# A change to a kernel

A Trainium2 kernel in raw Bass. Each change is traced through the code before it is run; then its result is given, and at the end why.

## The inputs

From the reference program:

~~~python
kernel_name = 'mk_adaln_d1_jaxref_r4_26d60f'
~~~

The reference program's inputs, by name, type and shape:

~~~text
L0_attn_X: float32 [2, 1024, 512]
L0_attn_W_in: float32 [512, 1536]
L0_attn_b_in: float32 [1536]
L0_attn_W_out: float32 [512, 512]
L0_attn_b_out: float32 [512]
L0_attn_gamma: float32 [512]
L0_attn_beta: float32 [512]
L0_ffn_gate_w: float32 [512, 8]
L0_ffn_w_gate: float32 [8, 512, 352]
L0_ffn_w_up: float32 [8, 512, 352]
L0_ffn_w_down: float32 [8, 352, 512]
L0_ffn_sw_gate: float32 [512, 704]
L0_ffn_sw_up: float32 [512, 704]
L0_ffn_sw_down: float32 [704, 512]
L0_c: float32 [2, 512]
L0_wmod: float32 [512, 3072]
~~~

## The kernel

This version passes the check below. Parts that the changes do not touch are left out, as marked.

~~~python
import numpy as np
import concourse.bass as bass
from concourse import mybir
from contextlib import ExitStack
F32, F32R, I32 = mybir.dt.float32, mybir.dt.float32r, mybir.dt.int32
ALU, ACT, AX = mybir.AluOpType, mybir.ActivationFunctionType, mybir.AxisListType
P = 128
B, S, D = 2, 1024, 512
T = B * S
NT = T // P
NB = NT // B
GT = 4
GN = GT * P
NG = T // GN
DC = D // P
Q4 = P // 4
ROT = D // 2
EPS = 1e-5
E, H, HS = 8, 352, 704
SM = [min(P, HS - P * m) for m in range(-(-HS // P))]
RM = [min(P, H - P * m) for m in range(-(-H // P))]
NS, NR = len(SM), len(RM)
CT = 5
CAP = (CT - 1) * P + P // 2
CR = [min(P, CAP - P * j) for j in range(CT)]
ROUNDS = -(-T // CAP)
MORE = 2 * T // (CAP + 1)
ENTRIES = E + MORE + (E + MORE) % 2
COLS = ENTRIES * CT
PAIRS = 2 * NT
HOTS = 3
HALF = CAP // 2
EW = 2 * DC * H + NR * D
Y_CHUNKS = {8: 0, 10: 1, 12: 2, 14: 3}
MISC = ["sin_a", "cos_a", "s1", "c1", "sin_b", "cos_b", "q0", "q1", "q2", "q3", "mod", "qbias", "a0", "a1"]
BY_VECTOR = ("c1", "mod", "qbias", "a0", "a1")
SLOT_A = {1: ["s1"], 2: ["sin_b"], 3: ["q0"], 4: ["q2"]}
SLOT_B = {0: ["sin_a", "cos_a"], 1: ["c1"], 2: ["cos_b"], 3: ["q1"], 4: ["q3"], 5: ["mod"], 6: ["qbias"], 9: ["a0"]}
def build(nc, X, W_in, b_in, W_out, b_out, gamma, beta, gate_w, w_gate, w_up, w_down,
          sw_gate, sw_up, sw_down, c, wmod, cos_t, sin_t, out):
    def dram(name, shape, dt=F32):
        return nc.dram_tensor(name, shape, dt, kind="Internal").ap()
# ... lines 43 to 46 left out
    with ctx:
        ctx.enter_context(nc.allow_non_contiguous_dma(reason="vectors of a few hundred values"))
        def sem(name):
            return ctx.enter_context(nc.semaphore(name))
        def region(stack):
            return lambda name, shape, dt=F32: stack.enter_context(nc.sbuf_tensor(name, shape, dt))
# ... lines 53 to 89 left out
        UP_LAST, UP_COL = HS, HS + SM[-1]
# ... lines 91 to 96 left out
        bc_sb, bc_cb, bc_g = bc_s, bc_gb, bc_c
# ... lines 98 to 116 left out
        rs = sb("rs", [P, 3, NT])
        nm1 = sb("nm1", [P, NT])
        nm2 = sb("nm2", [P, NT])
        std1 = sb("std1", [P, NT])
# ... lines 121 to 207 left out
        MOD_SLOT = (2, 3, 1, 0)
        bank = [ctx.enter_context(nc.psum_tensor(f"bank{i}", [P, GN], F32)) for i in range(8)]
        T_BANKS, K_BANKS, V_BANKS, W_BANK, MISC_BANK = (0, 1), (2, 4), (3, 5), 6, 7
        M_BANKS, H_BANKS = ((0, 1, 2, 3), (4, 5, 0, 1)), (7, 6)
        Y_BANKS, T2_BANKS, LG_BANK, PART_BANK = (2, 3), (6, 7), 1, 0
        GATE_BANKS, UP_BANKS, DOWN_BANKS, RT_BANKS = (2, 4), (3, 5), (6, 7), (0, 1)
        def gate_banks(g, m):
            return (GATE_BANKS[m % 2], UP_BANKS[m % 2]) if g or m >= DC else (GATE_BANKS[1], UP_BANKS[1])
        def s_down_bank(t):
            return bank[(6, 7, 0)[t % 3] if t < NT - GT else (6, 7)[t % 2]]
# ... lines 218 to 236 left out
        ve1_ready, rs1_ready, x_read = sem("ve1_ready"), sem("rs1_ready"), sem("x_read")
# ... lines 238 to 242 left out
        swq_hi, swq_lo, mk_mm, m32_ready = sem("swq_hi"), sem("swq_lo"), sem("mk_mm"), sem("m32_ready")
        m_hi, m_lo, h_mm, h32_ready = sem("m_hi"), sem("m_lo"), sem("h_mm"), sem("h32_ready")
        bh_hi, bh_ready, st_ready = sem("bh_hi"), sem("bh_ready"), sem("st_ready")
        xh_ready, y_mm, x2_ready = sem("xh_ready"), sem("y_mm"), sem("x2_ready")
        ve3_ready, rs3_ready, h2_ready = sem("ve3_ready"), sem("rs3_ready"), sem("h2_ready")
        x2_out = [sem(f"x2_out{j}") for j in range(GT)]
# ... lines 249 to 269 left out
        TURN_AT = [(0, 0, 1), (0, NS - 1, 0), (0, NS - 1, 1), (1, 0, 2), (1, 0, 3)]
        EW_AT = {0: 0, 1: 1, 3: 2}
        ROWS_AT = [(), (0, 1), (), (2, 3), (), (4,)]
        GB_AT = [(), (), (0,), (), (1, 2), (3,), (4,)]
        EW_PART = [(0, DC * H), (DC * H, 2 * DC * H), (2 * DC * H, EW)]
        def tile_rows(ap, t):
            return ap[t * P:(t + 1) * P, :]
        def tokens(t, part):
            j = t % GT
            return xt[:, t // GT, part, :, j * P:(j + 1) * P]
        def chunked(ap):
            return ap.rearrange("p (k n) -> p k n", k=DC)
        block = ctx.enter_context(nc.Block())
        @block.sync
        def _(sp):
            def load_shared_in(k):
                at, full = slice(k * P, (k + 1) * P), HS - SM[-1]
                sp.dma_start(sgraw[:, k, 0:HS], sw_gate[at, :]).then_inc(sg_in[k], 16)
                sp.dma_start(sgraw[:, k, UP_LAST:UP_COL], sw_up[at, full:HS]).then_inc(sg_in[k], 16)
                sp.dma_start(sgraw[:, k, UP_COL:], sw_up[at, 0:full]).then_inc(sg_in[k], 16)
            def load_shared_down():
                full = (NS - 1) * P
                sp.dma_start(sdraw[:, 0:NS - 1, :], sw_down[0:full, :].rearrange("(k p) n -> p k n", p=P))\
                    .then_inc(sd_in, 16)
                for at in (0, SM[-1]):
                    sp.dma_start(sdraw[at:at + SM[-1], NS - 1, :], sw_down[full:HS, :]).then_inc(sd_in, 16)
            def load_x(n):
                if n >= GT:
                    sp.wait_ge(x_read, n - GT + 1)
                sp.dma_start(xring[:, n % GT, :], tile_rows(X, n % NT)).then_inc(x_in[n % GT], 16)
            def load_mod(k):
                dst = slots[:, MOD_SLOT[k], :]
                sp.dma_start(dst, wmod[k * P:(k + 1) * P, 2 * D:6 * D]).then_inc(mod_in[k], 16)
            def load_square(dst, src, arrives):
                for h in range(2):
                    sp.dma_start(dst[:, 2 * h:2 * h + 2, :],
                                 src[2 * h * P:2 * (h + 1) * P, :].rearrange("(k p) n -> p k n", k=2)).then_inc(arrives, 16)
            def spread_mod(v, dst, arrives):
                sp.dma_start(dst[:, :, :], mod_d[:, v * D:(v + 1) * D].partition_broadcast(P)).then_inc(arrives, 16)
# ... lines 309 to 361 left out
            for k in range(1, DC):
                load_shared_in(k)
            sp.wait_ge(h32_ready, 1)
            spread_mod(1, bc_sb, sb_in)
            for t in range(NT):
                sp.wait_ge(x2_ready, t + 1)
                sp.dma_start(tile_rows(x2_d, t), rows[:, t % GT, :]).then_inc(x2_out[t % GT], 16)
                if t + GT < NT:
                    load_x(NT + t + GT)
                sp.wait_ge(h2_ready, t + 1)
                sp.dma_start(tile_rows(h2_d, t), hx[:, t % GT, :]).then_inc(h2_out[t % GT], 16)
                if t == NB:
                    sp.dma_start(out[T:T + CAP, :], X[0:CAP, :]).then_inc(pad_in, 16)
            for j in range(GT):
# ... lines 376 to 378 left out
            def load_x2(t):
                if t >= 2:
                    sp.wait_ge(s_out[t % 2], 16 * (t // 2))
                sp.wait_ge(x2_out[t % GT], 16 * (t // GT + 1))
                sp.dma_start(xrow[:, t % 2, :], tile_rows(x2_d, t)).then_inc(x2_in[t % 2], 16)
            def store_s(t):
                sp.wait_ge(s_row, t + 1)
                sp.dma_start(tile_rows(out, t), xrow[:, t % 2, :]).then_inc(s_out[t % 2], 16)
                if t + 2 < NT:
                    load_x2(t + 2)
# ... lines 389 to 428 left out
        def _(pool):
            steps = [0]
            def link(ins):
                steps[0] += 1
                ins.then_inc(pool_step, 1)
                pool.wait_ge(pool_step, steps[0])
# ... lines 435 to 441 left out
            def first_power(t):
                pool.wait_ge(ve1_ready, t + 1)
                pool.tensor_tensor(rs[:, 0, t:t + 1], ve[:, 0, t:t + 1], nhalf[:, 0:1], ALU.pow).then_inc(rs1_ready, 1)
            def second_power(t):
                pool.wait_ge(ve2_ready, t + 1)
                link(pool.tensor_tensor(rs[:, 1, t:t + 1], ve[:, 1, t:t + 1], nhalf[:, 0:1], ALU.pow))
                pool.tensor_tensor(nm2[:, t:t + 1], mv2[:, t, 0:1], rs[:, 1, t:t + 1], ALU.mult).then_inc(rs2_ready, 1)
            def token_weight(t):
                pool.wait_ge(v_sq, t + 1)
                link(pool.tensor_tensor(rnm[:, t, :], nrm[:, t, :], nhalf[:, :], ALU.pow))
                pool.tensor_tensor(wtok[:, t:t + 1], rnm[:, t, 0:1], rnm[:, t, 1:2], ALU.mult).then_inc(w_ready, 1)
            def third_power(t):
                pool.wait_ge(ve3_ready, t + 1)
                pool.tensor_tensor(rs[:, 2, t:t + 1], ve[:, 2, t:t + 1], nhalf[:, 0:1], ALU.pow).then_inc(rs3_ready, 1)
            first_power(0)
            first_power(1)
            link(pool.memset(asel[:, :], 0.0))
            link(pool.memset(asel[0:1, 4:5], 0.5))
            link(pool.memset(asel[Q4:Q4 + 1, 0:4], 0.25))
            link(pool.memset(asel[2 * Q4:2 * Q4 + 1, 0:4], 0.25))
            link(pool.memset(asel[2 * Q4:2 * Q4 + 1, 1:3], -0.25))
            link(pool.memset(asel[3 * Q4:3 * Q4 + 1, 0:4], 0.25))
            link(pool.memset(asel[3 * Q4:3 * Q4 + 1, 0:1], -0.25))
            pool.memset(asel[3 * Q4:3 * Q4 + 1, 2:3], -0.25).then_inc(consts, 1)
            pool.wait_ge(consts, 5)
            second_power(0)
            second_power(1)
            first_power(2)
            for t in range(NT):
                if t:
                    token_weight(t - 1)
                if t + 2 < NT:
                    second_power(t + 2)
                if t + 3 < NT:
                    first_power(t + 3)
            token_weight(NT - 1)
            for i, begun in enumerate((added, y_ready, down_mm, r_lo, r_mul)):
                pool.memset(begin[:, i:i + 1], 0.0).then_inc(begun, 1)
            for t in range(NT):
                third_power(t)
            for j in range(GT):
                pool.wait_ge(x2_out[j], 16 * NG)
                pool.wait_ge(h2_out[j], 16 * NG)
            pool.wait_ge(t2_mm, NT)
            pool.wait_ge(parts_mm, NG)
            link(pool.memset(upper[:, :], 1.0))
            pool.affine_select(out=upper[:, :], in_=upper[:, :], compare_op=ALU.is_gt, fill=0.0,
                               base=0, pattern=[[1, P]], channel_multiplier=-1)
            pool.iota(tab[:, :], pattern=[[0, COLS // CT], [P, CT]], base=T + 1, channel_multiplier=1)
            pool.iota(ent[:, 0:E], pattern=[[1, E]], base=0, channel_multiplier=0)
            pool.iota(iota_c[:, :], pattern=[[1, max(P, COLS)]], base=0, channel_multiplier=0,
                      allow_small_or_imprecise_dtypes=True)
            pool.iota(id1[:, :], pattern=[[P, NT]], base=1, channel_multiplier=1,
                      allow_small_or_imprecise_dtypes=True)
            pool.iota(iota8[:, :, :], pattern=[[0, NT], [1, E]], base=-E, channel_multiplier=0,
                      allow_small_or_imprecise_dtypes=True)
            pool.drain().then_inc(tab_ready, 1)
            def gather(w, par):
                pool.tensor_copy(gi[:, par, :], gidx[:, bass.ds(w * CT, CT)]).then_inc(gi_ready, 1)
                pool.wait_ge(gi_ready, w + 1)
                if not isinstance(w, int):
                    pool.wait_ge(rt_mm, CT * (w - 1))
                elif w:
                    pool.wait_ge(s_gu_mm, NS * NG)
                pool.nop(nofuse=True)
                for j in range(CT):
                    pool.indirect_dma_start(out=picked[par][:, j, :], out_offset=None, in_=h2_d,
                                            in_offset=bass.IndirectOffsetOnAxis(ap=gi[:, par, j:j + 1], axis=0))\
                        .then_inc(picked_in[par], 16)
            def scatter(u, par):
                pool.tensor_copy(si[:, par, :], tab[:, bass.ds(u * CT, CT)]).then_inc(si_ready, 1)
                pool.wait_ge(si_ready, u + 1)
                for j in range(CT):
                    pool.wait_ge(y_ready, CT * u + j + 1 + 1)
                    pool.nop(nofuse=True)
                    pool.indirect_dma_start(out=out, out_offset=bass.IndirectOffsetOnAxis(ap=si[0:CR[j], par, j:j + 1], axis=0),
                                            in_=y[0:CR[j], j, :], in_offset=None, compute_op=ALU.add).then_inc(y_out, 16)
                pool.wait_ge(y_out, 16 * CT * (u + 1))
                pool.nop(nofuse=True).then_inc(added, 1)
# ... lines 521 to 539 left out
        def _(act):
            def shared_in_hi(k):
                act.wait_ge(sg_in[k], 48)
                nc.scalar.activation(sgu[:, 0, k, :], sgraw[:, k, :], ACT.Copy).then_inc(sg_hi, 1)
            def shared_down_hi(half):
                act.wait_ge(sd_in, 48)
                at = slice(half * NS // 2, (half + 1) * NS // 2)
                nc.scalar.activation(sd[:, 0, at, :], sdraw[:, at, :], ACT.Copy).then_inc(sd_hi, 1)
            def weights_hi(i):
                act.wait_ge(kv_in[i], 32)
                for k in range(DC):
                    nc.scalar.activation(wkv[:, 0, i, k, :], rawkv[i][:, k, :], ACT.Copy,
                                         scale=gb_col[:, 0, k:k + 1]).then_inc(w_hi, 1)
            def bias_row_hi(i):
                act.wait_ge(bias_mm, i + 1)
                nc.scalar.activation((bk, bv)[i][:, :], bank[(W_BANK, MISC_BANK)[i]][:, :], ACT.Copy).then_inc(bias_hi, 1)
            def normed(t):
                act.wait_ge(rs2_ready, t + 1)
                if t >= 2:
                    act.wait_ge(t_mm, t - 1)
                nc.scalar.activation(hz[:, 2 + t % 2, :], hz[:, t % 2, :], ACT.Identity, bias=nm2[:, t:t + 1],
                                     scale=rs[:, 1, t:t + 1]).then_inc(z_ready, 1)
            def tokens_hi(t):
                act.wait_ge(t_mm, t + 1)
                if t == 2 * GT:
                    act.wait_ge(misc_mm, MISC.index("mod") + 1)
                nc.scalar.activation(tokens(t, 0), chunked(bank[T_BANKS[t % 2]][:, :]), ACT.Copy).then_inc(t_hi, 1)
            def k_row(t):
                act.wait_ge(k_mm, t + 1)
                if t >= 2:
                    act.wait_ge(multiplied, t - 1)
                nc.scalar.activation(ksb[:, t % 2, :], bank[K_BANKS[t % 2]][:, :], ACT.Copy).then_inc(k_copied, 1)
            def k_square(t):
                if t:
                    act.wait_ge(v_sq, t)
                nc.scalar.activation(junk[:, :], bank[K_BANKS[t % 2]][:, :], ACT.Square,
                                     accum_out=nrm[:, t, 0:1]).then_inc(k_sq, 1)
            def v_square(t):
                act.wait_ge(v_mm, t + 1)
                act.wait_ge(k_sq, t + 1)
                act.wait_ge(multiplied, t + 1)
                nc.scalar.activation(junk[:, :], bank[V_BANKS[t % 2]][:, :], ACT.Square,
                                     accum_out=nrm[:, t, 1:2]).then_inc(v_sq, 1)
            def read_misc(name):
# ... lines 584 to 590 left out
                else:
                    half = slice(0, GT) if name[-1] == "a" else slice(GT, NB)
                    src = src.rearrange("p (t f) -> p t f", t=GT)
                    if name[0] == "s":
                        last = nc.scalar.activation(cs[:, half, 0, :], src, ACT.Copy, scale=2.0)
                    else:
                        last = nc.scalar.activation(cs[:, half, 1, :], src, ACT.Identity, bias=ones[:, 0:1], scale=-2.0)
                last.then_inc(misc_read, 1)
            def a_rows(b):
                act.wait_ge(w_mm, NB * (b + 1))
                nc.scalar.activation(arow[:, b, :], bank[W_BANK][:, b * ROT:(b + 1) * ROT], ACT.Copy).then_inc(arow_ready, 1)
            def scaled_q(b, k):
                act.wait_ge(a_ready, b + 1)
                if b:
                    act.wait_ge(mk_mm, k + 1)
                elif k == 0:
                    act.wait_ge(misc_mm, MISC.index("qbias") + 1)
                    act.wait_ge(wo_lo, DC)
                nc.scalar.activation(swq[:, 0, k, :], wqT[:, k, :], ACT.Copy, scale=a_col[:, b, k:k + 1]).then_inc(swq_hi, 1)
            act.wait_ge(c_in, 16 * B)
            nc.scalar.activation(scT[:, :, :], cT[:, :, :], ACT.Silu)
# ... lines 612 to 627 left out
            for t in range(NT):
                if t:
# ... lines 630 to 632 left out
                    v_square(t - 1)
                if t == NB + 1:
                    a_rows(0)
                k_row(t)
                if t + 1 < NT:
                    tokens_hi(t + 1)
                k_square(t)
                for name in SLOT_A.get(t, ()):
                    read_misc(name)
                if t + 2 < NT:
                    normed(t + 2)
                if t in (7, 8):
                    act.wait_ge(wo_in, 32)
                    for k in (2 * (t - 7), 2 * (t - 7) + 1):
                        nc.scalar.activation(wo[:, 0, k, :], rawo[:, k, :], ACT.Copy).then_inc(wo_hi, 1)
                if NB + 2 <= t < NB + 2 + DC:
                    scaled_q(0, t - NB - 2)
            v_square(NT - 1)
            a_rows(1)
            act.wait_ge(w_mm, NT)
            for k in range(DC):
                scaled_q(1, k)
                if k in (1, 2):
                    shared_in_hi(k - 1)
            def m_block_hi(b, i):
                act.wait_ge(m32_ready, DC * b + i + 1)
                nc.scalar.activation(mw[:, b, 0, i, :], m32[:, i, :], ACT.Copy).then_inc(m_hi, 1)
            def x_normed(t):
                n = NT + t
                act.wait_ge(x_in[n % GT], 16 * (n // GT + 1))
                nc.scalar.activation(xring[:, n % GT, :], xring[:, n % GT, :], ACT.Identity, bias=nm1[:, t:t + 1],
                                     scale=rs[:, 0, t:t + 1]).then_inc(xh_ready, 1)
            def tokens2_hi(t):
                g, j = t // GT, t % GT
                act.wait_ge(t2_mm, t + 1)
                if t == 0:
                    act.wait_ge(m_lo, B * DC)
                if g and j == 0:
                    act.wait_ge(parts_mm, g)
                src = chunked(bank[T2_BANKS[t % 2]][:, :])
                nc.scalar.activation(tmp[:, :, j * P:(j + 1) * P], src, ACT.Copy)
                nc.scalar.activation(tokens(t, 0), src, ACT.Copy).then_inc(t2_hi, 1)
            def read_parts(g):
                act.wait_ge(parts_mm, g + 1)
                if g:
                    act.wait_ge(lg_mm, g)
                nc.scalar.activation(turned, bank[PART_BANK][:, 0:P], ACT.Copy).then_inc(parts_read, 1)
            def s_silu_of(g, m):
                n = NS * g + m
                r = SM[m]
                act.wait_ge(s_gu_mm, n + 1)
                if n == 0:
                    act.wait_ge(h2_ready, NB)
                if n >= 3:
                    act.wait_ge(s_lo, n - 2)
                nc.scalar.activation(gbuf[n % 3][0:r, :], bank[gate_banks(g, m)[0]][0:r, :], ACT.Silu).then_inc(s_silu, 1)
            def s_hi_of(g, m):
                n = NS * g + m
                r = SM[m]
                act.wait_ge(s_mul, n + 1)
                if g:
                    act.wait_ge(s_down_mm, GT * g)
                nc.scalar.activation(gtS[0:r, m, 0, :], gbuf[n % 3][0:r, :], ACT.Copy).then_inc(s_hi, 1)
# ... lines 696 to 698 left out
            shared_in_hi(2)
            act.wait_ge(h32_ready, 1)
            nc.scalar.activation(bh[:, :], junk[:, :], ACT.Copy).then_inc(bh_hi, 1)
            act.wait_ge(bh_ready, 1)
            shared_in_hi(3)
            act.wait_ge(st_ready, 1)
            x_normed(0)
            x_normed(1)
# ... lines 707 to 746 left out
            def picked_hi(w, par, steps):
                for s in steps:
                    act.wait_ge(rt_mm, CT * w + s + 1)
                    src = bank[RT_BANKS[(par + s) % 2]]
                    if s < DC:
                        nc.scalar.activation(ht[par][:, 0, s, 0:GN], src[:, :], ACT.Copy).then_inc(rt_hi, 1)
                    else:
                        nc.scalar.activation(ht[par][:, 0, :, GN:CAP], chunked(src[:, :])[:, :, 0:CR[-1]],
                                             ACT.Copy).then_inc(rt_hi, 1)
            def select_gb(u, par, j):
                if j == 0:
                    act.wait_ge(wc_ready, u + 1)
                    act.wait_ge(y_ready, CT * u + 1)
                nc.scalar.activation(gsel[:, j, :], bc_gb[:, 1, :], ACT.Copy, scale=wc[:, par, 1, j:j + 1])\
                    .then_inc(gs_ready, 1)
            def r_silu_of(u, par, c):
                half, m = divmod(c, NR)
                r = RM[m]
                act.wait_ge(gu_mm, 2 * NR * u + c + 1)
                act.wait_ge(r_lo, 2 * NR * u + max(c - 2, 0) + 1)
                nc.scalar.activation(gbuf[c % 3][0:r, 0:HALF], bank[GATE_BANKS[c % 2]][0:r, 0:HALF], ACT.Silu)\
                    .then_inc(r_silu, 1)
            def r_hi_of(u, par, c):
                half, m = divmod(c, NR)
                r = RM[m]
                act.wait_ge(r_mul, 2 * NR * u + c + 1 + 1)
                if c == 0:
                    act.wait_ge(down_mm, CT * u + 1)
                nc.scalar.activation(gtR[0:r, 0, m, half * HALF:(half + 1) * HALF], gbuf[c % 3][0:r, 0:HALF],
                                     ACT.Copy)\
                    .then_inc(r_hi, 1)
# ... lines 778 to 819 left out
        def _(dve):
            steps = [0]
            def link(ins):
                steps[0] += 1
                ins.then_inc(dve_step, 1)
                dve.wait_ge(dve_step, steps[0])
            def shared_in_lo(k):
                dve.wait_ge(sg_hi, k + 1)
                dve.tensor_tensor(sgu[:, 1, k, :], sgraw[:, k, :], sgu[:, 0, k, :].bitcast(F32), ALU.subtract)\
                    .then_inc(sg_lo, 1)
            def shared_down_lo(half):
                dve.wait_ge(sd_hi, half + 1)
                at = slice(half * NS // 2, (half + 1) * NS // 2)
                dve.tensor_tensor(sd[:, 1, at, :], sdraw[:, at, :], sd[:, 0, at, :].bitcast(F32), ALU.subtract)\
                    .then_inc(sd_lo, 1)
                if half:
                    dve.wait_ge(sd_lo, 2)
                    dve.memset(sd[SM[-1]:P, 1, NS - 1, :].bitcast(F32), 0.0).then_inc(sd_lo, 1)
            def statistics(row, mv, ve_col, ready):
                link(dve.bn_stats(st6[:, :], row))
                link(dve.bn_aggr(mv, st6[:, :]))
                dve.tensor_scalar_add(ve_col, mv[:, 1:2], EPS).then_inc(ready, 1)
            def x_statistics(t):
                dve.wait_ge(x_in[t % GT], 16 * (t // GT + 1))
                statistics(xring[:, t % GT, :], mv1[:, t, :], ve[:, 0, t:t + 1], ve1_ready)
            def modulated(t):
                b, row = t // NB, hz[:, t % 2, :]
                dve.wait_ge(rs1_ready, t + 1)
                if t >= 2:
                    dve.wait_ge(z_ready, t - 1)
                if t == 0:
                    dve.wait_ge(s0_ready, 1)
                if t == NB:
                    dve.wait_ge(misc_read, MISC.index("c1") + 1)
                dve.scalar_tensor_tensor(row, xring[:, t % GT, :], mv1[:, t, 0:1], bc_c[:, b, :], ALU.subtract, ALU.mult)\
                    .then_inc(x_read, 1)
                dve.wait_ge(x_read, t + 1)
                link(dve.scalar_tensor_tensor(row, row, rs[:, 0, t:t + 1], bc_s[:, b, :], ALU.mult, ALU.add))
                link(dve.bn_stats(st6[:, :], row))
                link(dve.bn_aggr(mv2[:, t, :], st6[:, :]))
                dve.tensor_scalar_add(ve[:, 1, t:t + 1], mv2[:, t, 1:2], EPS)
                dve.tensor_scalar_mul(mv2[:, t, 0:1], mv2[:, t, 0:1], -1.0).then_inc(ve2_ready, 1)
            def tokens_lo(t):
                dve.wait_ge(t_hi, t + 1)
                dve.tensor_tensor(tokens(t, 1), chunked(bank[T_BANKS[t % 2]][:, :]), tokens(t, 0).bitcast(F32),
                                  ALU.subtract).then_inc(t_lo, 1)
            def weights_lo(i, chunks=range(DC)):
                for k in chunks:
                    dve.wait_ge(w_hi, DC * i + k + 1)
                    dve.scalar_tensor_tensor(wkv[:, 1, i, k, :], rawkv[i][:, k, :], gb_col[:, 0, k:k + 1],
                                             wkv[:, 0, i, k, :].bitcast(F32), ALU.mult, ALU.subtract).then_inc(w_lo, 1)
            def bias_rows(i):
                dve.wait_ge(bias_hi, i + 1)
                dve.scalar_tensor_tensor((bk, bv)[i][:, :], (bk, bv)[i][:, :].bitcast(F32), nodd[:, :],
                                         bank[(W_BANK, MISC_BANK)[i]][:, :], ALU.mult, ALU.add).then_inc(bias_ready, 1)
            def products(t):
                def pairs(a):
                    return a.rearrange("p (f two) -> p f two", two=2)
# ... lines 878 to 886 left out
                if t < GT:
                    dve.wait_ge(misc_read, MISC.index("cos_a") + 1)
                elif t < NB:
                    dve.wait_ge(misc_read, MISC.index("cos_b") + 1)
                def rotary(a):
                    return a.rearrange("p (i f two) -> p i f two", i=2, two=2)
                table = cs[:, t % NB, :, :].unsqueeze(3).to_broadcast([P, 2, P, 2])
                dve.tensor_tensor(rotary(tq[:, t % 2, :]), rotary(prod[:, t % 2, 0:D]), table, ALU.mult)\
                    .then_inc(turned_kv, 1)
            def read_misc(name):
# ... lines 897 to 903 left out
                elif name[0] == "a":
# ... lines 905 to 908 left out
                    link(dve.tensor_copy(qah[:, b, 0, :], q_col[:, 1, :]))
                    dve.tensor_tensor(qah[:, b, 1, :], q_col[:, 1, :], qah[:, b, 0, :].bitcast(F32), ALU.subtract)\
                        .then_inc(a_ready, 1)
                else:
# ... lines 913 to 920 left out
            def wo_lo_part(k):
                dve.wait_ge(wo_hi, k + 1)
                dve.tensor_tensor(wo[:, 1, k, :], rawo[:, k, :], wo[:, 0, k, :].bitcast(F32), ALU.subtract)\
                    .then_inc(wo_lo, 1)
            def scaled_q_lo(b, k):
                dve.wait_ge(swq_hi, DC * b + k + 1)
                dve.scalar_tensor_tensor(swq[:, 1, k, :], wqT[:, k, :], a_col[:, b, k:k + 1],
                                         swq[:, 0, k, :].bitcast(F32), ALU.mult, ALU.subtract).then_inc(swq_lo, 1)
            junk_rows = bc_ga[:, 0, :]
            dve.wait_ge(consts, 1)
# ... lines 931 to 953 left out
            for t in range(NT):
# ... lines 955 to 965 left out
                if t in (8, 9):
                    wo_lo_part(2 * (t - 8))
                    wo_lo_part(2 * (t - 8) + 1)
                if NB + 2 <= t < NB + 2 + DC:
                    scaled_q_lo(0, t - NB - 2)
            products(NT - 1)
            read_misc("a1")
            for k in range(DC):
                scaled_q_lo(1, k)
                if k in (1, 2):
                    shared_in_lo(k - 1)
            def m_block(b, i):
                dve.wait_ge(mk_mm, DC * (b + 1))
                dve.scalar_tensor_tensor(m32[:, i, :], bank[M_BANKS[b][i]][:, :], gb_col[:, 0, i:i + 1], bc_ga[:, b, :],
                                         ALU.mult, ALU.mult).then_inc(m32_ready, 1)
            def m_block_lo(b, i):
                dve.wait_ge(m_hi, DC * b + i + 1)
                dve.tensor_tensor(mw[:, b, 1, i, :], m32[:, i, :], mw[:, b, 0, i, :].bitcast(F32), ALU.subtract)\
                    .then_inc(m_lo, 1)
            def y_bias(b):
                at = slice(0, P) if b == 0 else slice(Q4, 2 * Q4)
                row = junk[at, :]
                dve.wait_ge(h_mm, b + 1)
                link(dve.tensor_tensor(row, bank[H_BANKS[b]][at, :], bout[at, :], ALU.add))
                link(dve.tensor_tensor(row, row, bc_s[at, b, :], ALU.add))
                link(dve.tensor_tensor(row, row, bc_ga[at, b, :], ALU.mult))
            def y_bias_rows():
                dve.wait_ge(bh_hi, 1)
                dve.scalar_tensor_tensor(bh[:, :], bh[:, :].bitcast(F32), nodd[:, :], junk[:, :],
                                         ALU.mult, ALU.add).then_inc(bh_ready, 1)
            def residual_part(t):
                n, b = NT + t, t // NB
                dve.wait_ge(xh_ready, t + 1)
                dve.scalar_tensor_tensor(u[:, t % 2, :], bc_g[:, b, :], std1[:, t:t + 1], xring[:, n % GT, :],
                                         ALU.add, ALU.mult).then_inc(x_read, 1)
            def second_rows(t):
                j = t % GT
                dve.wait_ge(y_mm, t + 1)
                if t >= GT:
                    dve.wait_ge(x2_out[j], 16 * (t // GT))
                dve.wait_ge(x_read, NT + t + 1)
                dve.scalar_tensor_tensor(rows[:, j, :], u[:, t % 2, :], mv1[:, t, 0:1], bank[Y_BANKS[t % 2]][:, :],
                                         ALU.add, ALU.add).then_inc(x2_ready, 1)
                dve.wait_ge(x2_ready, t + 1)
                statistics(rows[:, j, :], mv2[:, t, :], ve[:, 2, t:t + 1], ve3_ready)
            def ffn_rows(t):
                j, b = t % GT, t // NB
                dve.wait_ge(rs3_ready, t + 1)
                if t >= GT:
                    dve.wait_ge(h2_out[j], 16 * (t // GT))
                    dve.wait_ge(t2_mm, t - GT + 1)
                link(dve.scalar_tensor_tensor(hx[:, j, :], rows[:, j, :], mv2[:, t, 0:1], bc_cb[:, b, :],
                                              ALU.subtract, ALU.mult))
                dve.scalar_tensor_tensor(hx[:, j, :], hx[:, j, :], rs[:, 2, t:t + 1], bc_sb[:, b, :],
                                         ALU.mult, ALU.add).then_inc(h2_ready, 1)
            def tokens2_lo(t):
                dve.wait_ge(t2_hi, t + 1)
                dve.tensor_tensor(tokens(t, 1), chunked(bank[T2_BANKS[t % 2]][:, :]), tokens(t, 0).bitcast(F32),
                                  ALU.subtract).then_inc(t2_lo, 1)
            def s_mul_of(g, m):
                n = NS * g + m
                r = SM[m]
                dve.wait_ge(s_silu, n + 1)
                up = bank[gate_banks(g, m)[0]][r:P, :] if r == P // 2 else bank[gate_banks(g, m)[1]][0:r, :]
                dve.tensor_tensor(gbuf[n % 3][0:r, :], gbuf[n % 3][0:r, :], up, ALU.mult)\
                    .then_inc(s_mul, 1)
            def s_lo_of(g, m):
                n = NS * g + m
                r = SM[m]
                dve.wait_ge(s_hi, n + 1)
                to = gtS[:, m, 1, :] if r == P else gtS[r:P, m, 0, :]
                dve.tensor_tensor(to, gbuf[n % 3][0:r, :], gtS[0:r, m, 0, :].bitcast(F32), ALU.subtract)\
                    .then_inc(s_lo, 1)
            dve.wait_ge(ga_in, 16)
            dve.wait_ge(swq_lo, B * DC)
            for i in range(DC):
                m_block(0, i)
            for i in range(DC):
                m_block_lo(0, i)
            shared_in_lo(2)
            dve.wait_ge(bout_in, 16)
            y_bias(0)
            y_bias(1)
            for b in range(B):
                last = dve.tensor_tensor(bc_g[:, b, :], bc_c[:, b, :], bc_ga[:, b, :], ALU.mult)
            last.then_inc(h32_ready, 1)
            dve.scalar_tensor_tensor(nm1[:, :], mv1[:, :, 0], -1.0, rs[:, 0, :], ALU.mult, ALU.mult)
            dve.reciprocal(std1[:, :], rs[:, 0, :]).then_inc(st_ready, 1)
            dve.wait_ge(h32_ready, 1)
            dve.wait_ge(st_ready, 1)
            y_bias_rows()
            shared_in_lo(3)
            dve.wait_ge(mk_mm, B * DC)
            residual_part(0)
            dve.wait_ge(cb_in, 16)
            dve.wait_ge(sb_in, 16)
            for t in range(NT):
                second_rows(t)
                if t + 1 < NT:
                    residual_part(t + 1)
                if t >= 2:
                    tokens2_lo(t - 2)
                if t < 2:
                    m_block(1, 2 * t)
                    m_block(1, 2 * t + 1)
                if t - 1 in Y_CHUNKS:
                    s_lo_of(0, Y_CHUNKS[t - 1])
                ffn_rows(t)
                if t < 2:
                    m_block_lo(1, 2 * t)
                    m_block_lo(1, 2 * t + 1)
                if t in Y_CHUNKS:
                    s_mul_of(0, Y_CHUNKS[t])
            def one_hots(first, n):
                for i in range(first, min(first + n, PAIRS)):
                    k, t, at = i // NT, i % NT, i % HOTS
                    if i >= HOTS:
                        dve.wait_ge(hot_mm, i - HOTS + 1)
                    col = sl[:, k, t, :]
                    dve.tensor_scalar(hot_row[:, at, :], iota_c[:, 0:P], rr[:, k, t, :], None, ALU.is_equal)
                    dve.tensor_scalar(hot_col[:, at, 0, :], iota_c[:, 0:COLS], col, id1[:, t:t + 1], ALU.is_equal, ALU.mult)
                    dve.tensor_scalar(hot_col[:, at, 1, :], iota_c[:, 0:COLS], col, wt_hi[:, k, t, :].bitcast(F32),
                                      ALU.is_equal, ALU.mult)
                    dve.tensor_scalar(hot_col[:, at, 2, :], iota_c[:, 0:COLS], col, wt_lo[:, k, t, :],
                                      ALU.is_equal, ALU.mult).then_inc(hot_ready, 1)
            def shared(g):
                for m in range((DC, 2, 0, 0)[g], NS):
                    s_mul_of(g, m)
                    if m > (DC, 0, 0, 0)[g]:
                        s_lo_of(g, m - 1)
                    if not g and m == DC:
                        tokens2_lo(NT - 2)
                        tokens2_lo(NT - 1)
                        shared_down_lo(0)
                    if g == 1 and m >= 3:
                        (slot_counts, slot_entries, slots)[m - 3]()
                    if g == 2:
                        one_hots(HOTS * (m + 3), HOTS)
# ... lines 1104 to 1108 left out
            def shared_rows(g, tiles=range(GT)):
                b = g // (NG // B)
                for j in tiles:
                    t = GT * g + j
                    dve.wait_ge(s_down_mm, t + 1)
                    link(dve.tensor_tensor(srow[:, t % 2, :], s_down_bank(t)[:, :], bc_gb[:, b, :], ALU.mult))
                    dve.wait_ge(x2_in[t % 2], 16 * (t // 2 + 1))
                    dve.tensor_tensor(xrow[:, t % 2, :], xrow[:, t % 2, :], srow[:, t % 2, :], ALU.add).then_inc(s_row, 1)
            full_e = [P, NT, E]
            def gate_scores():
                dve.wait_ge(lg_mm, NG)
                link(dve.tensor_copy(lg[:, :, :], bank[LG_BANK][:, :].rearrange("p (t e) -> p t e", t=NT)[:, :, 0:E]))
                link(dve.tensor_reduce(mx[:, 0, :, 0], lg[:, :, :], AX.X, ALU.max))
                dve.tensor_tensor(sc[:, :, :], lg[:, :, :], mx[:, 0, :, :].to_broadcast(full_e), ALU.subtract)\
                    .then_inc(lg_ready, 1)
            def highest_score():
                dve.wait_ge(exp_ready, 1)
                dve.wait_ge(tab_ready, 1)
                link(dve.tensor_reduce(mx[:, 0, :, 0], sc[:, :, :], AX.X, ALU.add))
                link(dve.reciprocal(mx[:, 1, :, 0], mx[:, 0, :, 0]))
                link(dve.tensor_tensor(sc[:, :, :], sc[:, :, :], mx[:, 1, :, :].to_broadcast(full_e), ALU.mult))
                top(0)
                link(dve.scalar_tensor_tensor(sc[:, :, :], oh[:, 0, :, :], -2.0, sc[:, :, :], ALU.mult, ALU.add))
            def second_score():
                top(1)
                dve.tensor_tensor(both[:, :, :], oh[:, 0, :, :], oh[:, 1, :, :], ALU.add).then_inc(both_ready, 1)
            def top(k):
                link(dve.tensor_reduce(wt[:, k, :, 0], sc[:, :, :], AX.X, ALU.max))
                link(dve.tensor_tensor(eq[:, :, :], sc[:, :, :], wt[:, k, :, :].to_broadcast(full_e), ALU.is_equal))
                link(dve.tensor_tensor(eq[:, :, :], eq[:, :, :], iota8[:, :, :], ALU.mult))
                link(dve.tensor_reduce(ix[:, k, :, 0], eq[:, :, :], AX.X, ALU.min))
                link(dve.tensor_tensor(oh[:, k, :, :], iota8[:, :, :], ix[:, k, :, :].to_broadcast(full_e), ALU.is_equal))
# ... lines 1141 to 1154 left out
            def slot_entries():
# ... lines 1156 to 1167 left out
                for r in range(2, ENTRIES - E, 2):
                    link(dve.scalar_tensor_tensor(cntf[:, 1:2], until[:, E - 1:E], float(r), cntf[:, 1:2], ALU.is_gt, ALU.add))
                link(dve.tensor_tensor(first, until, more, ALU.subtract))
                link(dve.scalar_tensor_tensor(first, first, -1.0, iota8[:, 0, :], ALU.add, ALU.subtract))
                link(dve.tensor_scalar_add(extra[:, 3 - was, :], until, -float(E)))
                link(dve.tensor_tensor(held[:, :, :], iota8[:, 0:E, :], extra[:, 3 - was, :].unsqueeze(2).to_broadcast([P, E, E]),
# ... lines 1174 to 1178 left out
            def slots():
                first = extra[:, 3, :]
                link(dve.tensor_tensor(upto[:, 0, :, :], upto[:, 1, :, :], upto[:, 0, :, :], ALU.subtract))
                link(dve.tensor_tensor(within[:, :, :], within[:, :, :], upto[:, 0, :, :], ALU.add))
                for k in range(2):
                    link(dve.tensor_tensor(upto[:, 1 + k, :, :], oh[:, k, :, :], within[:, :, :], ALU.mult))
                    link(dve.tensor_reduce(rr[:, k, :, 0], upto[:, 1 + k, :, :], AX.X, ALU.add))
                def flat(a):
                    return a[:, :, :, :].rearrange("p k t o -> p (k t o)")
# ... lines 1188 to 1203 left out
                link(dve.tensor_copy(flat(wt_hi), flat(wt)))
                dve.tensor_tensor(flat(wt_lo), flat(wt), flat(wt_hi).bitcast(F32), ALU.subtract).then_inc(slots_ready, 1)
                dve.wait_ge(slots_ready, 1)
            def columns():
# ... lines 1208 to 1221 left out
            def expert_lo(w, par, q):
                lo, hi = EW_PART[q]
                slot = (par + q) % 2
                dve.wait_ge(ew_hi, 3 * w + q + 1)
                parts = [(P, lo, hi, 0)]
                if q == 2:
                    full = H // P * D
                    parts = [(P, lo, lo + full, 0), (RM[-1], lo + full, hi, full)]
                for r, a, z, at in parts:
                    last = dve.tensor_tensor(ew[par][0:r, 1, a:z], ewst[0:r, slot, at:at + z - a],
                                             ew[par][0:r, 0, a:z].bitcast(F32), ALU.subtract)
                last.then_inc(ew_lo, 1)
            def picked_lo(w, par, steps):
                for s in steps:
                    dve.wait_ge(rt_hi, CT * w + s + 1)
                    src = bank[RT_BANKS[(par + s) % 2]][:, :]
                    at = (slice(s, s + 1), slice(0, GN)) if s < DC else (slice(0, DC), slice(GN, CAP))
                    src = src.rearrange("p (k t) -> p k t", k=1) if s < DC else chunked(src)[:, :, 0:CR[-1]]
                    dve.tensor_tensor(ht[par][:, 1, at[0], at[1]], src, ht[par][:, 0, at[0], at[1]].bitcast(F32),
                                      ALU.subtract).then_inc(rt_lo, 1)
            def turn_columns(w, par):
                dve.tensor_copy(wc[:, par, :, :], w01[:, :, bass.ds(w * CT, CT)]).then_inc(wc_ready, 1)
            def select_gb(u, par, j):
                dve.wait_ge(gs_ready, CT * u + j + 1)
                dve.scalar_tensor_tensor(gsel[:, j, :], bc_gb[:, 0, :], wc[:, par, 0, j:j + 1], gsel[:, j, :],
                                         ALU.mult, ALU.add).then_inc(gsel_ready, 1)
            def r_mul_of(u, c):
                half, m = divmod(c, NR)
                r = RM[m]
                dve.wait_ge(r_silu, 2 * NR * u + c + 1)
                dve.tensor_tensor(gbuf[c % 3][0:r, 0:HALF], gbuf[c % 3][0:r, 0:HALF], bank[UP_BANKS[c % 2]][0:r, 0:HALF], ALU.mult)\
                    .then_inc(r_mul, 1)
            def r_lo_of(u, c):
                half, m = divmod(c, NR)
                r, at = RM[m], slice(half * HALF, (half + 1) * HALF)
                dve.wait_ge(r_hi, 2 * NR * u + c + 1)
                dve.tensor_tensor(gtR[0:r, 1, m, at], gbuf[c % 3][0:r, 0:HALF], gtR[0:r, 0, m, at].bitcast(F32), ALU.subtract)\
                    .then_inc(r_lo, 1)
            def expert_rows(u, j, par):
                dve.wait_ge(down_mm, CT * u + j + 1 + 1)
                dve.wait_ge(gsel_ready, CT * u + j + 1)
                if j == 0:
                    dve.wait_ge(added, u + 1)
                r = CR[j]
                dve.tensor_tensor(y[0:r, j, :], bank[DOWN_BANKS[(par + j) % 2]][0:r, :], gsel[0:r, j, :], ALU.mult)\
                    .then_inc(y_ready, 1)
# ... lines 1268 to 1331 left out
        def _(pe):
            def product3(dst, a, b, first, last):
                nc.tensor.matmul(dst, a[0], b[0], start=first, stop=False)
                nc.tensor.matmul(dst, a[0], b[1], start=False, stop=False)
                return nc.tensor.matmul(dst, a[1], b[0], start=False, stop=last)
            def quarter(ap, k):
                return ap[k * Q4:(k + 1) * Q4, :]
            def first_rows():
                for k in range(DC):
                    pe.wait_ge(early_in[k], 16)
                    for i, to in enumerate((MISC_BANK, W_BANK)):
                        last = nc.tensor.matmul(quarter(bank[to], k), scw[:, k, :, :].rearrange("p b r -> p (b r)"),
                                                early[:, k, i * D:(i + 1) * D], start=True, stop=True)
                        if k == DC - 1:
                            last.then_inc(first_mm, 1)
            def spread_row(to, b, i):
                at = b * Q4 // B
                return nc.tensor.matmul(bank[to][:, :], rowsel[:, at:at + 1].to_broadcast([P, P]), mrow[:, i, :],
                                        start=True, stop=True)
            def bias_row(i):
                to = bank[(W_BANK, MISC_BANK)[i]]
                pe.wait_ge(kv_in[i], 32)
                for k in range(DC):
                    nc.tensor.matmul(quarter(to, k), gb_col[:, 1, k:k + 1].to_broadcast([P, Q4]), rawkv[i][:, k, :],
                                     start=True, stop=k > 0)
                pe.wait_ge(brow_in, 16)
                nc.tensor.matmul(quarter(to, 0), ones[0:1, 0:Q4], brow[:, (1 + i) * D:(2 + i) * D],
                                 start=False, stop=True).then_inc(bias_mm, 1)
            def transposes(t):
                pe.wait_ge(z_ready, t + 1)
                if t >= 2:
                    pe.wait_ge(t_lo, t - 1)
                for k in range(DC):
                    last = nc.tensor.transpose(bank[T_BANKS[t % 2]][:, k * P:(k + 1) * P],
                                               hz[:, 2 + t % 2, k * P:(k + 1) * P], ident[:, :])
                last.then_inc(t_mm, 1)
# ... lines 1368 to 1425 left out
            def q_columns(k, m):
                return rawq[:, k, m:ROT:2] if m < 2 else rawq[:, k, m * P:(m + 1) * P]
            def weighted_sums(t):
                b, at = t // NB, t % 2
                if t == NB:
                    pe.wait_ge(arow_ready, 1)
                pe.wait_ge(turned_kv, t + 1)
                pe.wait_ge(w_ready, t + 1)
                parts = (prod[:, at, D:], prod[:, at, ROT:D], tq[:, at, ROT:], tq[:, at, 0:ROT])
                for k, part in enumerate(parts):
                    last = nc.tensor.matmul(quarter(bank[W_BANK], k)[:, b * ROT:(b + 1) * ROT],
                                            wtok[:, t:t + 1].to_broadcast([P, Q4]), part,
                                            start=t % NB == 0, stop=t % NB == NB - 1)
                last.then_inc(w_mm, 1)
            def m_matmul(b, chunks=range(DC)):
                for k in chunks:
                    pe.wait_ge(swq_lo, DC * b + k + 1)
                    for i in range(DC):
                        if b and k == 0 and i >= 2:
                            pe.wait_ge(m32_ready, i - 1)
                        last = product3(bank[M_BANKS[b][i]][:, :], [swq[:, s, k, i * P:(i + 1) * P] for s in range(2)],
                                        [wo[:, s, k, :] for s in range(2)], k == 0, k == DC - 1)
                    last.then_inc(mk_mm, 1)
            def h_matmul(b):
                pe.wait_ge(a_ready, b + 1)
                for k in range(DC):
                    last = product3(bank[H_BANKS[b]][:, :], [qah[:, b, s, k:k + 1].to_broadcast([P, P]) for s in range(2)],
                                    [wo[:, s, k, :] for s in range(2)], k == 0, k == DC - 1)
                last.then_inc(h_mm, 1)
# ... lines 1455 to 1488 left out
            def shared_gate_up(g, chunks=range(NS)):
                for m in chunks:
# ... lines 1491 to 1499 left out
                    if n == DC:
                        pe.wait_ge(x2_ready, NT)
                    gate, up = gate_banks(g, m)
                    if r == P // 2:
# ... lines 1504 to 1517 left out
            def slot_sums(part):
                for i in range(HOTS * part, min(HOTS * (part + 1), PAIRS)):
                    pe.wait_ge(hot_ready, i + 1)
                    nc.tensor.matmul(bank[LG_BANK][:, 0:3 * COLS], hot_row[:, i % HOTS, :],
                                     hot_col[:, i % HOTS, :, :].rearrange("p i c -> p (i c)"),
                                     start=i == 0, stop=i == PAIRS - 1).then_inc(hot_mm, 1)
# ... lines 1524 to 1590 left out
            def y_matmul(t):
                b, to = t // NB, bank[Y_BANKS[t % 2]][:, :]
                if t >= 2:
                    pe.wait_ge(x2_ready, t - 1)
                if t % NB == 0:
                    pe.wait_ge(m_lo, DC * (b + 1))
                for k in range(DC):
                    product3(to, [tokens(t, s)[:, k, :] for s in range(2)], [mw[:, b, s, k, :] for s in range(2)],
# ... lines 1599 to 1603 left out
            def transposes2(t):
                pe.wait_ge(h2_ready, t + 1)
                if t >= 2:
                    pe.wait_ge(t2_lo, t - 1)
                for k in range(DC):
                    last = nc.tensor.transpose(bank[T2_BANKS[t % 2]][:, k * P:(k + 1) * P],
                                               hx[:, t % GT, k * P:(k + 1) * P], ident[:, :])
                last.then_inc(t2_mm, 1)
            def logit_parts(g):
                pe.wait_ge(t2_hi, GT * (g + 1))
                if g == 0:
                    pe.wait_ge(gw_in, 16)
                    pe.wait_ge(m32_ready, B * DC)
                w = P // GT
                for k in range(DC):
                    for j in range(GT):
                        last = nc.tensor.matmul(bank[PART_BANK][j * w:(j + 1) * w, 0:P], gw[:, k, :],
                                                tmp[:, k, j * P:(j + 1) * P], start=k == 0, stop=k == DC - 1)
                last.then_inc(parts_mm, 1)
            def gate_logits(g):
                pe.wait_ge(parts_read, g + 1)
                nc.tensor.transpose(bank[LG_BANK][:, g * P:(g + 1) * P], turned, ident[:, :]).then_inc(lg_mm, 1)
# ... lines 1626 to 1668 left out
_INS = ['L0_attn_X', 'L0_attn_W_in', 'L0_attn_b_in', 'L0_attn_W_out', 'L0_attn_b_out', 'L0_attn_gamma',
        'L0_attn_beta', 'L0_ffn_gate_w', 'L0_ffn_w_gate', 'L0_ffn_w_up', 'L0_ffn_w_down', 'L0_ffn_sw_gate',
        'L0_ffn_sw_up', 'L0_ffn_sw_down', 'L0_c', 'L0_wmod']
def rotary_tables():
    inv = np.float32(1.0) / np.float32(10000.0) ** (np.arange(0, ROT, 2, dtype=np.float32) / np.float32(ROT))
    angle = (np.arange(S, dtype=np.float32)[:, None] * inv[None, :].astype(np.float32)).T
    return np.ascontiguousarray(np.cos(angle)), np.ascontiguousarray(np.sin(angle))
def kernel(**inputs):
# ... lines 1677 to 1680 left out
    def give(name, a):
        a = np.ascontiguousarray(a)
        arrays[name] = a
        args.append(nc.dram_tensor(name, a.shape, mybir.dt.from_np(a.dtype), kind="ExternalInput").ap())
# ... lines 1685 to 1689 left out
    args.append(nc.dram_tensor("out_rows", (T + CAP, D), F32, kind="ExternalOutput").ap())
# ... lines 1691 to 1694 left out
~~~

## The check

Each version is built for the chip and then run in the instruction-level simulator with its race detector on. The run must end, and the outputs must be finite and agree with the reference within bounds. A version can fail by a data race, a semaphore race, a deadlock, NaN or inf, wrong values, a read of memory that it has not written, or a refusal by the build. The simulator fills memory that was never written with NaN and refuses most reads of bytes that still belong to an earlier tile.

## Change 1, to the kernel above

~~~diff
--- before.py
+++ after.py
@@ -477,8 +477,25 @@
             token_weight(NT - 1)
             for i, begun in enumerate((added, y_ready, down_mm, r_lo, r_mul)):
                 pool.memset(begin[:, i:i + 1], 0.0).then_inc(begun, 1)
+            def residual_part(t):
+                n = NT + t
+                pool.wait_ge(xh_ready, t + 1)
+                pool.tensor_tensor(u[:, t % 2, :], u[:, t % 2, :], xring[:, n % GT, :], ALU.mult).then_inc(x_read, 1)
+            def second_m_lo(i):
+                pool.wait_ge(m_hi, DC + i + 1)
+                pool.tensor_tensor(mw[:, 1, 1, i, :], m32[:, i, :], mw[:, 1, 0, i, :].bitcast(F32), ALU.subtract)\
+                    .then_inc(m_lo, 1)
+            pool.wait_ge(h32_ready, 1)
+            pool.wait_ge(st_ready, 1)
+            residual_part(0)
+            residual_part(1)
             for t in range(NT):
                 third_power(t)
+                if t < 2:
+                    second_m_lo(2 * t)
+                    second_m_lo(2 * t + 1)
+                if t + 2 < NT:
+                    residual_part(t + 2)
             for j in range(GT):
                 pool.wait_ge(x2_out[j], 16 * NG)
                 pool.wait_ge(h2_out[j], 16 * NG)
@@ -661,7 +678,13 @@
                 n = NT + t
                 act.wait_ge(x_in[n % GT], 16 * (n // GT + 1))
                 nc.scalar.activation(xring[:, n % GT, :], xring[:, n % GT, :], ACT.Identity, bias=nm1[:, t:t + 1],
-                                     scale=rs[:, 0, t:t + 1]).then_inc(xh_ready, 1)
+                                     scale=rs[:, 0, t:t + 1])
+                if t >= 2:
+                    act.wait_ge(x2_ready, t - 1)
+                else:
+                    act.wait_ge(mk_mm, B * DC)
+                nc.scalar.activation(u[:, t % 2, :], bc_g[:, t // NB, :], ACT.Identity, bias=std1[:, t:t + 1])\
+                    .then_inc(xh_ready, 1)
             def tokens2_hi(t):
                 g, j = t // GT, t % GT
                 act.wait_ge(t2_mm, t + 1)
@@ -993,11 +1016,6 @@
                 dve.wait_ge(bh_hi, 1)
                 dve.scalar_tensor_tensor(bh[:, :], bh[:, :].bitcast(F32), nodd[:, :], junk[:, :],
                                          ALU.mult, ALU.add).then_inc(bh_ready, 1)
-            def residual_part(t):
-                n, b = NT + t, t // NB
-                dve.wait_ge(xh_ready, t + 1)
-                dve.scalar_tensor_tensor(u[:, t % 2, :], bc_g[:, b, :], std1[:, t:t + 1], xring[:, n % GT, :],
-                                         ALU.add, ALU.mult).then_inc(x_read, 1)
             def second_rows(t):
                 j = t % GT
                 dve.wait_ge(y_mm, t + 1)
@@ -1056,13 +1074,10 @@
             y_bias_rows()
             shared_in_lo(3)
             dve.wait_ge(mk_mm, B * DC)
-            residual_part(0)
             dve.wait_ge(cb_in, 16)
             dve.wait_ge(sb_in, 16)
             for t in range(NT):
                 second_rows(t)
-                if t + 1 < NT:
-                    residual_part(t + 1)
                 if t >= 2:
                     tokens2_lo(t - 2)
                 if t < 2:
@@ -1071,9 +1086,6 @@
                 if t - 1 in Y_CHUNKS:
                     s_lo_of(0, Y_CHUNKS[t - 1])
                 ffn_rows(t)
-                if t < 2:
-                    m_block_lo(1, 2 * t)
-                    m_block_lo(1, 2 * t + 1)
                 if t in Y_CHUNKS:
                     s_mul_of(0, Y_CHUNKS[t])
             def one_hots(first, n):
~~~

### Trace

1. The diff, hunk by hunk.
   - Pool gains `residual_part` (multiplies `u[:, t % 2, :]` by `xring[:, n % GT, :]`, increments `x_read`) and `second_m_lo` (writes `mw[:, 1, 1, i, :]`, increments `m_lo`), waits on `h32_ready` and `st_ready`, and calls around `third_power`.
   - ACT `x_normed`: the increment leaves the first activation; a second one writes `u` from `bc_g` and `std1`, after a wait on `x2_ready` or `mk_mm`.
   - DVE loses the definition of `residual_part`.
   - DVE loses `residual_part(0)` and the in-loop call.
   - DVE loses `m_block_lo(1, ...)`.

2. Values and operands. Before, u = (bc_g + std1) * xring. Now ACT writes Identity(bc_g + std1) with a [P, 1] bias, and Pool multiplies by `xring`. The sizes are [128, 512] throughout, and the batch index `t // NB` is kept. All Pool operands (`u`, `xring`, `m32`, `mw`) belong to SBUF: `m32` feeds ACT and DVE as a staging copy taken out of `M_BANKS`. No Pool operand is a `bank`. The formula holds.

3. `bc_g` and `std1` before the first ACT read. DVE writes `bc_g` for both b with `last.then_inc(h32_ready, 1)`, and `std1` with `.then_inc(st_ready, 1)`. ACT runs `act.wait_ge(h32_ready, 1)` and `act.wait_ge(st_ready, 1)` before `x_normed(0)`. Both writers are covered.

4. Does `xh_ready` still announce the `xring` write? The first activation no longer increments. The second follows it on ACT, a strict FIFO queue by the Trainium skill's tensor engine page. FIFO alone speaks of queue order; here both outputs come from one in-order pipeline, and `tokens2_hi` has the same shape: `tmp` is written without an increment and PE reads it after `t2_hi`. The two activations touch different buffers, so no read-after-write exists between them. Pool waits `xh_ready, t + 1` and then reads both.

5. Reuse of `u`. For t=0 and 1 ACT waits `mk_mm` 8, the count that stood before DVE's first write. At t=2 it waits `x2_ready` 1, completed by `second_rows(0)`, the reader of slot 0. At t=9 it waits 8, meaning `second_rows(7)`, slot 1. At t=15 it waits 14, meaning `second_rows(13)`, slot 1. DVE reads `u` only after `x_read` NT + t + 1, which Pool's in-place multiply raises. Write, multiply, read and rewrite form a chain.

6. First write of `u`, possibly over older data. DVE used to write it after `y_bias_rows()` and `shared_in_lo(3)`. ACT waits `bh_ready`, covering the former, and `h32_ready`, covering both `h_mm` readers. `shared_in_lo(3)` touches `sgraw` and `sgu`; the placement of `u` is in omitted lines. The retained `mk_mm` condition names the `swq` and `wo` matmuls as the old users. No printed conflict appears.

7. Reuse of `xring`. Sync's `load_x(NT + t + GT)` waits `x_read` >= n - GT + 1 = NT + t + 1. For n=20 this is 17, Pool's `residual_part(0)`; for n=31 it is 28, `residual_part(11)`. The slot's last reader is the one that increments.

8. `x_read` now has two incrementing engines. DVE gives 1 to 16 in `modulated`. Can Pool add before 16? Pool waits `h32_ready`, which DVE raises after every `modulated`, each of which waits on its own `x_read`. Thus 17 onwards always follows 16, and each threshold is met by a fixed prefix.

9. `m_lo` also has two. DVE gives 1 to 4. Pool's fifth needs `m_hi` 5, which needs `m32_ready` 5, from `m_block(1, 0)`, behind `second_rows(0)`, behind `y_mm` 1, behind PE's wait for `m_lo` 4. PE's wait at t=8 and ACT's at `tokens2_hi(0)` ask for 8, so both include Pool's four. Pool reads `m32` before ACT may write `tmp` if those share bytes, because that wait is on `m_lo` 8.

10. Write of `mw[:, 1, 1]`. `m_hi` DC + i + 1 runs up to 8 for i=3. The bitcast source is written by ACT before that increment. DVE's earlier work is ordered through `m32_ready`. The lo write moves ahead of `ffn_rows`, whose operands are `hx`, `rows`, `mv2`, `rs` and `bc` buffers, none named `mw`.

11. Startup cycle between queues? Pool: residual 0, residual 1, power 0, lo 0 and 1, residual 2, power 1, lo 2 and 3, residual 3. DVE `second_rows(0)` needs residual 0. `ffn_rows(0)` needs power 0, which waits for `ve3_ready` 1 behind residual 0 and residual 1. `second_rows(1)` needs residual 1. `m_block(1, 0)` and `(1, 1)` precede `ffn_rows(0)`, so Pool's `m_hi` 5 and 6 can arrive. `ffn_rows(1)` needs power 1, behind residual 2, which needs `xh_ready` 3; `x_normed(2)` waits only for `x2_ready` 1. Then `second_rows(2)` needs residual 2, already passed. No cycle here.

12. Does ACT's `mk_mm` 8 wait stall PE? `m_matmul(1)` asks for `swq_lo` and `m32_ready` 1 and 2, all satisfied by DVE before `y_bias`. DVE already required `mk_mm` 8 before `second_rows(0)`, and ACT's `m_block_hi(0, ...)` work is wanted for `h32_ready` preparation by DVE earlier: `m_block_lo(0, i)` precedes it. So ACT has issued those.

13. Middle trip. Suppose ACT runs `x_normed(t + 2)` in trip t, as its two primed calls suggest. At t=9 `x_normed(11)` needs `x2_ready` 10, `second_rows(9)`. DVE's trip 8 before it needs `tokens2_lo(6)`, `s_mul_of(0, 0)` and power 8. Pool reaches power 8 after residual 9, which needs `xh_ready` 10 from `x_normed(9)`, earlier on ACT. The placement of `tokens2_hi`, `s_silu_of` and `s_hi_of` relative to `x_normed` in ACT's loop is omitted, as is part of `shared_gate_up` and `y_matmul`. A silu issued after a later `x_normed` could block; this cannot be decided from the printed lines.

14. Last trips. Pool runs residual 15 in trip 13, then powers 14 and 15. `x_normed(15)` waits `x2_ready` 14. `x_read` ends at 32 and `second_rows(15)` waits for 32. Later users of `bc_g` or `std1` that follow `x2_ready` NT follow ACT's reads through `x_read`. ACT's `h2_ready` NB wait before `gbuf` implies `second_rows(7)`, hence every b=0 read of `bc_g`.

15. Removed waits. The DVE `xh_ready` wait goes with its only consumer, and `second_rows` keeps the `x_read` wait. The `m_hi` wait moves to Pool. DVE still holds `mk_mm` before `m_block(1, ...)` reads banks.

16. Weighing. No certain fault was found. The riskiest new access is ACT's write of `u` while DVE may still read the slot, closed by `act.wait_ge(x2_ready, t - 1)`. The remaining doubt is a cycle through ACT's omitted loop, then aliasing of `u`. The forecast is a pass.

Verdict before the run: it passes the check (chance of passing: 77 in 100).

### Result

The version passed the check. It also gave the right result on a Trainium2 chip.

## Why change 1 passed

A near version failed with a data race:

~~~text
RaceCondition: Single-core race (core 0)
WRITE(u) without proper synchronization with prior op READ(swq) which is PE instruction #718, but this WRITE is only synchronized with PE instructions through #710.
Prior Instruction I-4787 :  PE Matmult out=[dt.float32@bank0_set:[[512, 128], [1, 512]]] in=[dt.float32r@wo_set+2048:[[4096, 128], [1, 512]], dt.float32r@swq_set+256:[[4096, 128], [1, 128]]] start_tensor_calc=False stop_tensor_calc=False tile_size=(128, 128) tile_position=(0, 0) 
[cut]
~~~

From that version to this one:

~~~diff
--- before.py
+++ after.py
@@ -682,4 +682,6 @@
                 if t >= 2:
                     act.wait_ge(x2_ready, t - 1)
+                else:
+                    act.wait_ge(mk_mm, B * DC)
                 nc.scalar.activation(u[:, t % 2, :], bc_g[:, t // NB, :], ACT.Identity, bias=std1[:, t:t + 1])\
                     .then_inc(xh_ready, 1)
~~~

The place most easily broken is the first write of `u`. The near version's message says that `WRITE(u)` conflicts with `READ(swq)`, so `u` and `swq` share bytes; their allocation is not printed. The old reader is PE: `in=...wo_set+2048, ...swq_set+256` with `out` in bank 0. That fits `m_matmul(1)` at k=0, i=2, second matmul of `product3`, because `M_BANKS[1][2]` is 0 and 2 * P is 256.

In the kernel before the change DVE made that write, after `dve.wait_ge(mk_mm, B * DC)`. The change gives it to ACT. Without the `else`, ACT at t = 0 and 1 had only waits such as `h32_ready` and `st_ready`, and the message finds PE ordered only through #710, while the read is #718. The writer's line is cut off, but ACT's new activation makes the first write of `u`, Pool's write follows it through `xh_ready`, and the one wait that repairs the race stands before ACT's write.

`act.wait_ge(mk_mm, B * DC)` waits for 8, the last increment of `m_matmul(1)`, so every `swq` read is finished. From t = 2, `act.wait_ge(x2_ready, t - 1)` puts the rewrite after `second_rows(t - 2)`, the slot's last reader. Pool's multiply waits on `xh_ready`, and `second_rows` waits on `x_read`.

The rule comes from the message and the code: a write into reused bytes that another engine read needs a wait on the engine that writes, covering the old reader.

The trace in hindsight. The forecast was right. Step 5 decided it: it matched ACT's `mk_mm` 8 to the count that stood before DVE's write, and step 6 named the `swq` and `wo` matmuls as the old users. The near run confirms the `swq` overlap. Step 16 ranked the reuse of a slot after DVE's read as riskiest; the near run shows that the first write over `swq` is where a missing line raced. Two clauses are inexact, without effect on the verdict. Step 10 says that the lo write moves ahead of `ffn_rows`, but it stands after `third_power(t)` on Pool and nothing printed orders it against `ffn_rows(t)` on DVE; the operands are differently named, as the step says. Step 11 says that `x_normed(2)` waits only for `x2_ready` 1, but it also waits for `x_in`.

Step 13, and in part step 11, rested on ACT's left-out loop; the pass settles the doubt about a cycle there. The doubts over aliasing in steps 6, 9 and 16 are settled for the simulator's race check, and the chip run gave the right result.

To carry over. When the first write of a buffer moves to another engine, list every wait that stood before it on the old engine, including one such as `mk_mm` that guards earlier readers of shared bytes under another name, and find each, or a wait that covers it, on the new engine before the write.
